# A change to a kernel

A Trainium2 kernel in raw Bass. Each change is traced through the code before it is run; then its result is given, and at the end why.

## The inputs

From the reference program:

~~~python
kernel_name = 'mk_adaln_ffn_d1_seqx_r4_e41378'
_drawn_inputs = setup_inputs
def setup_inputs(seed: int=0):
    np.random.seed(seed)
    _w = jnp.asarray
    def _rec_inputs():
        import jax
        import jax.numpy as jnp
        _rk = jax.random.key(seed)
        x = -7.109e-05 + 0.9999 * jax.random.normal(jax.random.fold_in(_rk, 1), (128, 64, 1024), jnp.float32)
        _lenS = 64 - jax.random.randint(jax.random.fold_in(_rk, 7), (128,), 0, max(1, 64 // 4) + 1, jnp.int32)
        _lenS2 = 64 - jax.random.randint(jax.random.fold_in(_rk, 8), (128,), 0, max(1, 64 // 4) + 1, jnp.int32)
        itok_B_0_15 = jax.random.randint(jax.random.fold_in(_rk, 11), (128,), 0, 16, jnp.int32)
        return (x, itok_B_0_15)
    x, itok_B_0_15 = _rec_inputs()
    def _L0_cond_setup():
        import jax, jax.numpy as jnp
        import numpy as np
        NUM_CONDITIONS = 16
        IN_CH = 64
        OUT_CH = 64
        B = 64
        T = 1024
        key = jax.random.key(seed)
        k_x, k_w, k_c = jax.random.split(key, 3)
        x = jax.random.normal(k_x, (B, IN_CH, T), dtype=jnp.float32)
        bound = float(np.sqrt(6.0 / IN_CH))
        weights = jax.random.uniform(k_w, (NUM_CONDITIONS, IN_CH, OUT_CH), dtype=jnp.float32, minval=-bound, maxval=bound)
        condition = jax.random.randint(k_c, (B,), 0, NUM_CONDITIONS, dtype=jnp.int64)
        return {'x': x, 'weights': weights, 'condition': condition}
    _L0_cond_all = _L0_cond_setup()
    _L0_cond_in = {k: v for k, v in _L0_cond_all.items() if k in ('weights',)}
    del _L0_cond_all
    def _L0_ffn_setup():
        import jax, jax.numpy as jnp
        import numpy as np
        FP8_MAX = 448.0
        EPS = 1e-12
        key = jax.random.key(seed)
        k1, k2 = jax.random.split(key)
        x = jax.random.normal(k1, (4, 512, 1024), dtype=jnp.float32)
        weight = jax.random.normal(k2, (1024, 1024), dtype=jnp.float32) * 0.02
        bias = jnp.zeros((1024,), dtype=jnp.float32)
        return {'x': x, 'weight': weight, 'bias': bias}
    _L0_ffn_all = _L0_ffn_setup()
    _L0_ffn_in = {k: v for k, v in _L0_ffn_all.items() if k in ('weight', 'bias')}
    del _L0_ffn_all
    return {'x': x, 'itok_B_0_15': itok_B_0_15, 'L0_cond_weights': _L0_cond_in['weights'], 'L0_ffn_weight': _L0_ffn_in['weight'], 'L0_ffn_bias': _L0_ffn_in['bias']}
def setup_inputs(seed=0):
    import zlib
    import numpy as np
    out = dict(_drawn_inputs(seed))
    spreads = {'L0_ffn_bias': (0.0, 0.1)}
    factors = {}
    for name, (base, spread) in spreads.items():
        noise = np.random.default_rng([zlib.crc32(name.encode()), seed]).standard_normal(out[name].shape)
        drawn = base * np.exp(spread * noise) if base else spread * noise
        out[name] = jnp.asarray(drawn.astype(out[name].dtype))
    for name, factor in factors.items():
        out[name] = (out[name] * factor).astype(out[name].dtype)
    return out
~~~

## The kernel

This version passes the check below.

~~~python
import concourse.bass as bass
from concourse import mybir
from contextlib import ExitStack
F32 = mybir.dt.float32
F16 = mybir.dt.float16
I16 = mybir.dt.int16
I32 = mybir.dt.int32
ALU = mybir.AluOpType
ACT = mybir.ActivationFunctionType
AX_X = mybir.AxisListType.X
P = 128
BANK = 512
Q_MAX = 448.0
EPS = 1e-12
RING = 8
SELS = 4
SLOTS = 49
TRANSIT = 5
HOLD = 6
def adaln_ffn_kernel(nc: bass.Bass, x, x_half, cond, cond_w, ffn_wt, ffn_b, out):
    B, C, T = x.shape
    D = C
    NCOND = cond_w.shape[1] // D
    _, O = ffn_wt.shape
    PAIRS = B * C // P
    TC = T // P
    HALVES = O // BANK
    GROUPS = PAIRS // SELS
    assert 2 * C == P and NCOND * D == T and T == 2 * BANK and O == HALVES * BANK and TC == 8 and PAIRS == 64
    x_rows = x.rearrange("b c t -> (b c) t")
    out_rows = out.rearrange("b c t -> (b c) t")
    LAST = PAIRS - RING
    PLACED = LAST - 3
    IN_PSUM = (PLACED, PLACED + 1, PAIRS - 1)
    LATE_SPILLS = (46, 47, 48, 49)
    spilled = [13, 17, 21, 22, 26, 29, 30, 33, 35, 38, 39, 42, *LATE_SPILLS]
    flipped = list(range(PLACED - 3, PLACED)) + list(range(LAST - 1, PAIRS - 2))
    copied = [p for p in range(PAIRS) if p not in IN_PSUM]
    kept = [p for p in copied if p not in spilled and p not in flipped]
    N_SPILL = len(spilled)
    assert len(kept) + len(flipped) + len(LATE_SPILLS) == SLOTS and not set(spilled) & set(flipped)
    def copies(p):
        return sum(k <= p for k in copied)
    LAST_SEL = 52
    FLIP_W = 5
    selected = list(range(LAST)) + [PAIRS - 1] + list(range(LAST, PAIRS - 1))
    W_AT = SLOTS - TC
    W_AT_PAIR = (1, 8, 9, 10, 14, 16, 17, 22)
    W_SCALE_AT = 33
    W_GROUP = 9
    def w_max_at(c):
        return 14 + 2 * c
    def w_clip_at(c):
        return 38 + 2 * c
    def w_free_at(c):
        return 38 + 4 * (c // 2)
    def place_first():
        free = [(0, slot, None) for slot in range(RING, W_AT)]
        free += [(w_free_at(c), W_AT + c, PAIRS + c) for c in range(TC)]
        slot_of, before = {}, {}
        for p in range(PLACED):
            taken = min((f for f in free if f[0] <= p), key=lambda f: f[:2])
            free.remove(taken)
            slot_of[p], before[p] = taken[1:]
            if p in spilled:
                free.append((p + HOLD, taken[1], p))
        return slot_of, before
    slot_of, before = place_first()
    def x_slot(p):
        return SLOTS if p == PAIRS - 1 else p % RING
    def y_slot(p):
        return slot_of[p] if p < PLACED else x_slot(p)
    def x_count(p):
        return p // RING + (p % RING > 0)
    order = [IN_PSUM[0], IN_PSUM[1], kept[0], IN_PSUM[2]] + kept[1:] + spilled
    for k, p in enumerate(flipped):
        order.insert(17 + 5 * k, p)
    flip_steps = [order.index(p) for p in flipped]
    IN_TURN = 3
    FLIP_ROUND = 8
    FLIP_TURN = 6
    FLIP_PLACE = 8
    BACKS = 12
    STORES = 16
    in_turn = [n for n in range(PAIRS) if n not in flip_steps]
    def rounds(n):
        return sum(k not in flip_steps for k in range(n + 1))
    BUFFERS = (0, 2, 3, 1)
    FEW = len(BUFFERS)
    def second_pass_slots():
        free, transfers, x_of, back_of, ready = [(-1.0, "spilled", p, y_slot(p)) for p in LATE_SPILLS], [], {}, {}, []
        for n, p in enumerate(order):
            if n in flip_steps:
                free.append((n + 1.0, "turned", n, y_slot(p)))
            elif p in kept and n != FLIP_PLACE:
                free.append((max(n - 1.6, 0.7), "y", n, y_slot(p)))
            transfers.append((n + 2.6, "store", n))
            ready.append((max(n - 7.0, -1.0), "x", n))
        ready += [(17.0 + 2.3 * j, "back", j) for j in range(N_SPILL)]
        for due, kind, n in sorted(ready):
            taken = min(free)
            free.remove(taken)
            at = max(due, taken[0])
            transfers.append((at, kind, n))
            if kind == "x":
                x_of[n] = taken[1:]
                free.append((max(at, n + 2.6) + 3.0, "result", n, taken[3]))
            else:
                back_of[n] = taken[1:]
                step = order.index(spilled[n])
                free.append((step - 1.6, "y", step, taken[3]))
        return x_of, back_of, [t[1:] for t in sorted(transfers)]
    x_of, back_of, transfers = second_pass_slots()
    def x_slot2(n):
        return x_of[n][2]
    def y_slot2(n):
        return back_of[spilled.index(order[n])][2] if order[n] in spilled else y_slot(order[n])
    LAST_PARTS = [slice(0, BANK), slice(BANK, BANK + BANK // 2), slice(BANK + BANK // 2, O)]
    FIRST_PIECES = [(0, 1), (1, 3), (3, TC)]
    with ExitStack() as ctx:
        def sb(name, shape, dt):
            return ctx.enter_context(nc.sbuf_tensor(name, shape, dt))
        def sem(name):
            return ctx.enter_context(nc.semaphore(name))
        slots = sb("slots", [P, SLOTS + 1, T], F32)
        w_qt = sb("w_qt", [P, TC, O], F16)
        w_sel = sb("w_sel", [P, SELS, P], F32)
        x_q = sb("x_q", [P, 2, T], I16)
        cond_in = sb("cond_in", [1, B], I32)
        w_max = sb("w_max", [P, TC], F32)
        y_max = sb("y_max", [P, PAIRS + 1], F32)
        part_max = sb("part_max", [P, 2], F32)
        all_max = sb("all_max", [P, 2], F32)
        scale = sb("scale", [P, 2], F32)
        scal = sb("scal", [P, 3], F32)
        y_dram = nc.dram_tensor("y_dram", [N_SPILL * P, T], F32)
        bias = slots[:, SLOTS, :]
        w_all = slots[:, SLOTS, :].rearrange("p (k d) -> p k d", k=NCOND)
        consts = x_q[:, :, :].rearrange("p b t -> p (b t)").bitcast(F32)
        ident = consts[:, 0:P]
        ones = consts[:, P:2 * P]
        cond_raw = consts[0:1, 2 * P:2 * P + B].bitcast(I32)
        q_places = [x_q[:, 0, :], x_q[:, 1, :], w_sel[:, :, :].rearrange("p q d -> p (q d)").bitcast(I16)]
        flip_place = slots[:, y_slot(order[FLIP_PLACE]), 0:BANK].bitcast(I16)
        w_pair = consts[:, 3 * P:(3 + FLIP_W) * P].rearrange("p (k d) -> p k d", k=FLIP_W)
        def x_q_of(n):
            return q_places[in_turn.index(n) % IN_TURN]
        def staged(k):
            return slots[:, y_slot2(flip_steps[k]), BANK:].bitcast(F16)
        def turned(k):
            return slots[:, y_slot2(flip_steps[k]), 0:BANK].bitcast(F16)
        def w_raw(c):
            return slots[:, W_AT + c, :]
        def w_int(c):
            return w_qt[:, c, :].bitcast(I16)
        ps = ctx.enter_context(nc.psum_tensor("ps", [P, 4, T], F32))
        last_quarter = ps[:, 0, 0:BANK // 2]
        max_rows = [ps[:, buf, 0:P] for buf in (2, 0)]
        unread = [ps[:, buf, BANK:] for buf in (2, 0)]
        def y_at(p):
            return ps[:, 2 + IN_PSUM.index(p) if p in IN_PSUM[:2] else p % 2, :]
        def product_at(n):
            return ps[:, BUFFERS[n % FEW], :]
        s_cond = sem("cond_ready")
        s_wcond = sem("cond_w_loaded")
        s_wload = [sem(f"w_loaded{c}") for c in range(TC)]
        s_xload = [sem(f"x_loaded{r}") for r in range(RING)]
        s_spill = [sem(f"y_spilled{r}") for r in range(TRANSIT)]
        s_xback = [sem(f"x_loaded_again{r}") for r in range(BACKS)]
        s_yback = [sem(f"y_back{r}") for r in range(4)]
        s_stored = [sem(f"out_stored{r}") for r in range(STORES)]
        s_zero = sem("consts_zeroed")
        s_ones = sem("ones_ready")
        s_const = sem("consts_ready")
        s_sel = sem("w_sel_ready")
        s_selfirst = sem("first_pairs_second_block_ready")
        s_bias = sem("bias_loaded")
        s_chain = sem("dve_chain")
        s_part = sem("max_of_each_partition")
        s_rows = sem("max_in_all_rows")
        s_scal = sem("scales_ready")
        s_wint = sem("w_rounded")
        s_wclip = sem("w_clipped")
        s_round = sem("y_rounded")
        s_biased = sem("x_plus_bias_ready")
        s_xq = sem("x_q_ready")
        s_xhalf = {p: [sem(f"x{p}_loaded{h}") for h in range(2)] for p in (0, PAIRS - 1)}
        s_yfirst = sem("last_y_first_half_done")
        s_rfirst = sem("first_pieces_rounded")
        s_xqfirst = sem("first_pieces_of_x_q_ready")
        s_copyfirst = sem("last_copy_first_half_done")
        s_flround = sem("flipped_y_rounded")
        s_flclip = sem("flipped_y_clipped")
        s_turned = [sem(f"flipped_y_turned{k}") for k in range(len(flipped))]
        s_warm = sem("array_kept_busy")
        s_y = sem("y_done")
        s_yred = sem("y_reduced")
        s_ycopy = sem("y_copied")
        s_main = sem("product_done")
        s_fin = sem("out_ready")
        block = ctx.enter_context(nc.Block())
        @block.sync
        def _(sp):
            def load_x(p):
                if p in s_xhalf:
                    for h in range(2):
                        half_t = slice(h * BANK, (h + 1) * BANK)
                        sp.dma_start(slots[:, x_slot(p), half_t], x_rows[p * P:(p + 1) * P, half_t]
                                     ).then_inc(s_xhalf[p][h], 16)
                    return
                rows = x_half[flipped.index(p)] if p in flipped else x_rows[p * P:(p + 1) * P, :]
                sp.dma_start(slots[:, x_slot(p), :], rows).then_inc(s_xload[x_slot(p)], 16)
            def spill(p):
                sp.wait_ge(s_ycopy, 2 + copies(p))
                j = spilled.index(p)
                sp.dma_start(y_dram[j * P:(j + 1) * P, :], slots[:, y_slot(p), :]).then_inc(s_spill[j % TRANSIT], 16)
            sp.dma_start(slots[0:C, SLOTS, :], cond_w).then_inc(s_wcond, 16)
            for p in range(RING):
                load_x(p)
            for p in range(LAST - 1):
                sp.wait_ge(s_y, RING + p + 1)
                load_x(p + RING)
                if p - 1 in spilled and p - 1 not in LATE_SPILLS:
                    spill(p - 1)
                if p in W_AT_PAIR:
                    c = W_AT_PAIR.index(p)
                    sp.dma_start(w_raw(c), ffn_wt[c * P:(c + 1) * P, :]).then_inc(s_wload[c], 16)
            def wait_for_slot(had):
                kind, m, _ = had
                if kind == "y":
                    sp.wait_ge(s_round, rounds(m))
                elif kind == "spilled":
                    j = spilled.index(m)
                    sp.wait_ge(s_yred, 2 + m + 1)
                    sp.wait_ge(s_spill[j % TRANSIT], 16 * (j // TRANSIT + 1))
                elif kind == "turned":
                    sp.wait_ge(s_main, 2 + m + 1)
                else:
                    sp.wait_ge(s_stored[m % STORES], 16 * (m // STORES + 1))
            def load_again(n):
                wait_for_slot(x_of[n])
                sp.dma_start(slots[:, x_slot2(n), :], x_rows[order[n] * P:(order[n] + 1) * P, :]
                             ).then_inc(s_xback[n % BACKS], 16)
            def store(n):
                sp.wait_ge(s_fin, FEW + n + 1)
                sp.dma_start(out_rows[order[n] * P:(order[n] + 1) * P, :], slots[:, x_slot2(n), :]
                             ).then_inc(s_stored[n % STORES], 16)
            def y_back(j):
                wait_for_slot(back_of[j])
                sp.dma_start(slots[:, back_of[j][2], :], y_dram[j * P:(j + 1) * P, :]).then_inc(s_yback[j % 4], 16)
            sp.wait_ge(s_sel, PAIRS)
            load_x(PAIRS - 1)
            for p in LATE_SPILLS:
                spill(p)
            for kind, n in transfers[:len(LATE_SPILLS)]:
                load_again(n)
            sp.wait_ge(s_y, RING + PAIRS)
            sp.dma_start(bias, ffn_b.rearrange("(a o) -> a o", a=1).broadcast_to([P, O])).then_inc(s_bias, 16)
            for kind, n in transfers[len(LATE_SPILLS):]:
                if kind == "x":
                    load_again(n)
                elif kind == "back":
                    y_back(n)
                elif n < PAIRS - 1:
                    store(n)
            for k, part in enumerate(LAST_PARTS):
                sp.wait_ge(s_fin, FEW + PAIRS + k)
                sp.dma_start(out_rows[order[PAIRS - 1] * P:(order[PAIRS - 1] + 1) * P, part],
                             slots[:, x_slot2(PAIRS - 1), part]).then_inc(s_stored[STORES - 1], 16)
            for r in range(STORES):
                sp.wait_ge(s_stored[r], 16 * (PAIRS // STORES + (r == STORES - 1) * (len(LAST_PARTS) - 1)))
        @block.gpsimd
        def _(pool):
            pool.memset(w_sel[:, :, :], 0.0).then_inc(s_zero, 1)
            pool.memset(ident, 0.0).then_inc(s_zero, 1)
            pool.wait_ge(s_zero, 2)
            pool.affine_select(out=ident, in_=ident, compare_op=ALU.not_equal, fill=1.0, base=0,
                               pattern=[[-1, P]], channel_multiplier=1).then_inc(s_const, 1)
            def place_w(p, h):
                cols = slice(h * D, (h + 1) * D)
                if p in flipped:
                    return slice(0, P), w_pair[:, flipped.index(p) % FLIP_W, cols]
                rows = slice(h * C, (h + 1) * C)
                return rows, w_sel[rows, p % SELS, cols]
            def indices(pairs):
                _, idx = nc.values_load_multi_w_load_instructions(
                    cond_in[0:1, bass.ds(pairs * 4, 4)], engines=[mybir.EngineType.Pool], min_val=0, max_val=NCOND - 1,
                    skip_runtime_bounds_check_because="cond_in is clamped to the table's range")
                return idx
            def take(p, idx, batches=range(2)):
                for h in batches:
                    rows, place = place_w(p, h)
                    last = pool.tensor_copy(place, w_all[rows, bass.ds(idx[2 * (p % 2) + h], 1), :]
                                            .rearrange("p a d -> p (a d)"))
                last.then_inc(s_sel, 1)
            def select(group, first=False, chunks=()):
                for q in range(SELS):
                    if q % 2 == 0:
                        idx = indices(group * (SELS // 2) + q // 2)
                    if first and q < 2:
                        pool.wait_ge(s_wcond, 16 + q)
                    pool.wait_ge(s_y, group * SELS + (RING - SELS + q + 1))
                    p = group * SELS + q
                    if chunks and (p in flipped) != (p - 1 in flipped):
                        pool.wait_ge(s_sel, p)
                    take(p if chunks else q, idx, range(1 if first and q == 0 else 2))
                    if chunks and q % 2 == 1:
                        pool.wait_ge(s_sel, group * SELS + q + 1)
                        if chunks[0] == 0 and q == 1:
                            pool.wait_ge(s_scal, 1)
                        round_w(chunks[q // 2])
                        pool.wait_ge(s_wint, 1 + chunks[q // 2] + 1)
            def round_w(c):
                pool.wait_ge(s_wint, 1 + c)
                pool.tensor_scalar(w_int(c), w_raw(c), scal[:, 0:1], 0.0, ALU.mult, ALU.add).then_inc(s_wint, 1)
            pool.wait_ge(s_const, 1)
            pool.wait_ge(s_cond, 17)
            select(0, first=True)
            with pool.Fori(1, W_GROUP) as group:
                select(group)
            pool.sem_inc(s_wint, 1)
            for k in range(TC // 2):
                select(W_GROUP + k, chunks=(2 * k, 2 * k + 1))
            for p in selected[LAST_SEL:]:
                idx = indices(p // 2)
                done = selected.index(p)
                if (p in flipped) != (selected[done - 1] in flipped):
                    pool.wait_ge(s_sel, done)
                if p in flipped:
                    k = flipped.index(p)
                    if k >= FLIP_W:
                        pool.wait_ge(s_y, RING + flipped[k - FLIP_W] + 1)
                else:
                    user = max(n for n in range(p) if n % SELS == p % SELS and n not in flipped)
                    pool.wait_ge(s_y, RING + user + 1)
                take(p, idx)
        @block.tensor
        def _(pe):
            pe.sem_inc(s_y, RING)
            pe.sem_inc(s_main, 2)
            def spread_max(col):
                pe.wait_ge(s_part, col + 1)
                pe.matmul(max_rows[col], part_max[:, col:col + 1].broadcast_to([P, P]), ident, start=True, stop=True
                          ).then_inc(s_rows, 1)
            def keep_busy(count):
                for _ in range(count):
                    last = pe.matmul(unread[1], w_qt[:, 0, 0:P], w_qt[:, 0, BANK:], start=True, stop=True)
                return last
            def y_of(p):
                pe.wait_ge(s_sel, selected.index(p) + 1)
                if p == 0:
                    pe.wait_ge(s_selfirst, 1)
                if p in copied or p == PAIRS - 1:
                    pe.wait_ge(s_ycopy, copies(p - 1) + 1)
                elif p == IN_PSUM[0]:
                    pe.wait_ge(s_scal, 1)
                if p not in s_xhalf:
                    pe.wait_ge(s_xload[x_slot(p)], 16 * x_count(p))
                if p in flipped:
                    for g in range(2):
                        for h in range(2):
                            rows, cols = slice(g * C, (g + 1) * C), slice(h * D, (h + 1) * D)
                            last = pe.matmul(y_at(p)[cols, g * BANK:(g + 1) * BANK], w_pair[rows, flipped.index(p) % FLIP_W, cols],
                                             slots[rows, x_slot(p), h * BANK:(h + 1) * BANK], start=True, stop=True,
                                             tile_position=(g * C, h * D))
                    last.then_inc(s_y, 1)
                    return
                for c in range(TC):
                    if p in s_xhalf and c % (TC // 2) == 0:
                        pe.wait_ge(s_xhalf[p][c // (TC // 2)], 16)
                    last = pe.matmul(y_at(p)[:, c * P:(c + 1) * P], slots[:, x_slot(p), c * P:(c + 1) * P],
                                     w_sel[:, p % SELS, :], start=True, stop=True)
                    if p == PAIRS - 1 and c == TC // 2 - 1:
                        last.then_inc(s_yfirst, 1)
                last.then_inc(s_y, 1)
            pe.wait_ge(s_ones, 1)
            for _ in range(9):
                pe.matmul(unread[0][:, 0:P], ones, ones, start=True, stop=True)
            pe.wait_ge(s_const, 1)
            for p in range(PAIRS - 1):
                if p == W_SCALE_AT:
                    spread_max(0)
                y_of(p)
            pe.wait_ge(s_wclip, TC)
            y_of(PAIRS - 1)
            pe.wait_ge(s_yred, 2 + PAIRS - 1)
            pe.wait_ge(s_copyfirst, 1)
            keep_busy(3)
            pe.wait_ge(s_ycopy, 2 + len(copied))
            spread_max(1)
            keep_busy(6).then_inc(s_warm, 1)
            def product_half(n, half, c, weights):
                half_out = slice(half * BANK, (half + 1) * BANK)
                return pe.matmul(product_at(n)[:, half_out], weights[:, c * P:(c + 1) * P].bitcast(F16),
                                 w_qt[:, c, half_out], start=(c == 0), stop=(c == TC - 1))
            def product_waits(n):
                pe.wait_ge(s_fin, n + 1)
                if n in flip_steps:
                    pe.wait_ge(s_turned[flip_steps.index(n)], 16)
                else:
                    pe.wait_ge(s_xq, rounds(n))
            def product(n):
                product_waits(n)
                weights = turned(flip_steps.index(n)) if n in flip_steps else x_q_of(n)
                for c in range(TC):
                    for half in range(HALVES):
                        last = product_half(n, half, c, weights)
                last.then_inc(s_main, 1)
            pe.wait_ge(s_warm, 1)
            for c in range(TC):
                for k, (first, end) in enumerate(FIRST_PIECES):
                    if c == first and end < TC:
                        pe.wait_ge(s_xqfirst, k + 1)
                    if c == first and end == TC:
                        pe.wait_ge(s_xq, 1)
                for half in range(HALVES):
                    last = product_half(0, half, c, x_q_of(0))
            last.then_inc(s_main, 1)
            for n in range(1, PAIRS - 1):
                product(n)
            product_waits(PAIRS - 1)
            for c in range(TC):
                last = product_half(PAIRS - 1, 0, c, x_q_of(PAIRS - 1))
            last.then_inc(s_main, 1)
            for part, bank in zip(LAST_PARTS[1:], (product_at(PAIRS - 1)[:, LAST_PARTS[1]], last_quarter)):
                if bank is last_quarter:
                    pe.wait_ge(s_fin, FEW + PAIRS - 3)
                for c in range(TC):
                    last = pe.matmul(bank, x_q_of(PAIRS - 1)[:, c * P:(c + 1) * P].bitcast(F16),
                                     w_qt[:, c, part], start=(c == 0), stop=(c == TC - 1))
                last.then_inc(s_main, 1)
        @block.scalar
        def _(act):
            act.dma_start(cond_raw, cond.rearrange("(a b) -> a b", a=1)).then_inc(s_cond, 16)
            act.sem_inc(s_ycopy, 2)
            for p in copied:
                slot = y_slot(p)
                gone = before.get(p)
                if gone in spilled:
                    j = spilled.index(gone)
                    act.wait_ge(s_spill[j % TRANSIT], 16 * (j // TRANSIT + 1))
                    act.wait_ge(s_yred, 2 + gone + 1)
                elif gone is not None:
                    act.wait_ge(s_wint, 1 + gone - PAIRS + 1)
                if p == copied[-1]:
                    act.wait_ge(s_yred, 2 + p + 1)
                else:
                    act.wait_ge(s_y, RING + p + 1)
                if p == copied[-1]:
                    act.activation(slots[:, slot, BANK:], y_at(p)[:, BANK:], ACT.Copy).then_inc(s_copyfirst, 1)
                    act.activation(slots[:, slot, 0:BANK], y_at(p)[:, 0:BANK], ACT.Copy).then_inc(s_ycopy, 1)
                else:
                    act.activation(slots[:, slot, :], y_at(p), ACT.Copy).then_inc(s_ycopy, 1)
            def round_y(n, y):
                i = in_turn.index(n)
                if i >= IN_TURN:
                    act.wait_ge(s_main, 2 + in_turn[i - IN_TURN] + 1)
                act.activation(x_q_of(n), y, ACT.Copy, scale=scal[:, 1:2]).then_inc(s_round, 1)
            act.wait_ge(s_scal, 2)
            for n in range(PAIRS):
                if n == 0:
                    for first, end in FIRST_PIECES:
                        piece = slice(first * P, end * P)
                        act.activation(x_q[:, 0, piece], y_at(order[0])[:, piece], ACT.Copy, scale=scal[:, 1:2]
                                       ).then_inc(s_round if end == TC else s_rfirst, 1)
                elif order[n] in IN_PSUM:
                    round_y(n, y_at(order[n]))
                elif n not in flip_steps:
                    if order[n] in spilled:
                        j = spilled.index(order[n])
                        act.wait_ge(s_yback[j % 4], 16 * (j // 4 + 1))
                    round_y(n, slots[:, y_slot2(n), :])
                if n + FLIP_ROUND in flip_steps:
                    k = flip_steps.index(n + FLIP_ROUND)
                    act.wait_ge(s_round, rounds(FLIP_PLACE))
                    if k > 0:
                        act.wait_ge(s_flclip, k)
                    act.activation(flip_place, slots[:, y_slot2(flip_steps[k]), :], ACT.Copy, scale=scal[:, 1:2]
                                   ).then_inc(s_flround, 1)
                if n + FLIP_TURN in flip_steps:
                    k = flip_steps.index(n + FLIP_TURN)
                    act.wait_ge(s_flclip, k + 1)
                    act.dma_start_transpose(turned(k).rearrange("p (c q) -> p c q", c=TC), staged(k)).then_inc(s_turned[k], 16)
        @block.vector
        def _(dve):
            done = [0]
            def link(ins):
                done[0] += 1
                ins.then_inc(s_chain, 1)
                dve.wait_ge(s_chain, done[0])
            def scales(col):
                dve.wait_ge(s_rows, col + 1)
                link(dve.tensor_reduce(all_max[:, col:col + 1], max_rows[col], axis=AX_X, op=ALU.max))
                link(dve.tensor_scalar(scale[:, col:col + 1], all_max[:, col:col + 1], 1.0 / Q_MAX, EPS,
                                       ALU.mult, ALU.max))
                dve.reciprocal(scal[:, col:col + 1], scale[:, col:col + 1]).then_inc(s_scal, 1)
            dve.memset(ones, 1.0).then_inc(s_ones, 1)
            dve.sem_inc(s_yred, 2)
            dve.sem_inc(s_fin, FEW)
            dve.wait_ge(s_cond, 16)
            dve.tensor_scalar(cond_in[:, :], cond_raw, 0.0, float(NCOND - 1), ALU.max, ALU.min).then_inc(s_cond, 1)
            dve.wait_ge(s_cond, 17)
            _, idx = nc.values_load_multi_w_load_instructions(
                cond_in[0:1, 0:2], engines=[mybir.EngineType.DVE], min_val=0, max_val=NCOND - 1,
                skip_runtime_bounds_check_because="cond_in is clamped to the table's range")
            dve.wait_ge(s_zero, 2)
            dve.wait_ge(s_wcond, 16)
            dve.tensor_copy(w_sel[C:P, 0, D:P], w_all[0:C, bass.ds(idx[1], 1), :].rearrange("p a d -> p (a d)")
                            ).then_inc(s_selfirst, 1)
            dve.tensor_copy(slots[C:P, SLOTS, :], slots[0:C, SLOTS, :]).then_inc(s_wcond, 1)
            def reduce_y(p, y):
                dve.tensor_reduce(y_max[:, p:p + 1], y, axis=AX_X, op=ALU.max, apply_absolute_value=True
                                  ).then_inc(s_yred, 1)
            for p in range(PAIRS - 1):
                if p in copied[:-1]:
                    dve.wait_ge(s_ycopy, 2 + copies(p))
                    reduce_y(p, slots[:, y_slot(p), :])
                else:
                    dve.wait_ge(s_y, RING + p + 1)
                    reduce_y(p, y_at(p))
                for c in range(TC):
                    if w_max_at(c) == p:
                        dve.wait_ge(s_wload[c], 16)
                        link(dve.tensor_reduce(w_max[:, c:c + 1], w_raw(c), axis=AX_X, op=ALU.max,
                                               apply_absolute_value=True))
                if p == w_max_at(TC):
                    dve.tensor_reduce(part_max[:, 0:1], w_max[:, :], axis=AX_X, op=ALU.max).then_inc(s_part, 1)
                if p == W_SCALE_AT - 1:
                    scales(0)
                for c in range(TC):
                    if w_clip_at(c) == p:
                        dve.wait_ge(s_wint, 1 + c + 1)
                        dve.tensor_scalar(w_qt[:, c, :], w_int(c), -Q_MAX, Q_MAX, ALU.max, ALU.min
                                          ).then_inc(s_wclip, 1)
            p = IN_PSUM[-1]
            for h in range(2):
                if h == 0:
                    dve.wait_ge(s_yfirst, 1)
                else:
                    dve.wait_ge(s_y, RING + p + 1)
                dve.tensor_reduce(y_max[:, p + h:p + h + 1], y_at(p)[:, h * BANK:(h + 1) * BANK], axis=AX_X,
                                  op=ALU.max, apply_absolute_value=True).then_inc(s_yred, 1)
            dve.wait_ge(s_yred, 2 + PAIRS + 1)
            dve.tensor_reduce(part_max[:, 1:2], y_max[:, :], axis=AX_X, op=ALU.max).then_inc(s_part, 1)
            scales(1)
            dve.tensor_tensor(scal[:, 2:3], scale[:, 0:1], scale[:, 1:2], ALU.mult).then_inc(s_scal, 1)
            dve.wait_ge(s_scal, 3)
            def clip(n):
                if n not in flip_steps:
                    dve.wait_ge(s_round, rounds(n))
                    dve.tensor_scalar(x_q_of(n).bitcast(F16), x_q_of(n), -Q_MAX, Q_MAX, ALU.max, ALU.min
                                      ).then_inc(s_xq, 1)
                if n + FLIP_ROUND in flip_steps:
                    k = flip_steps.index(n + FLIP_ROUND)
                    dve.wait_ge(s_flround, k + 1)
                    dve.tensor_scalar(staged(k), flip_place, -Q_MAX, Q_MAX, ALU.max, ALU.min).then_inc(s_flclip, 1)
            def add_bias(n):
                dve.wait_ge(s_xback[n % BACKS], 16 * (n // BACKS + 1))
                xn = slots[:, x_slot2(n), :]
                dve.tensor_tensor(xn, xn, bias, ALU.add).then_inc(s_biased, 1)
            def finish(n, part=slice(0, O), more=0, product=None):
                dve.wait_ge(s_main, n + 3 + more)
                dve.wait_ge(s_biased, n + 1)
                xn = slots[:, x_slot2(n), part]
                product = product_at(n)[:, part] if product is None else product
                dve.scalar_tensor_tensor(xn, product, scal[:, 2:3], xn, ALU.mult, ALU.add).then_inc(s_fin, 1)
            for k, (first, end) in enumerate(FIRST_PIECES):
                piece = slice(first * P, end * P)
                if end == TC:
                    dve.wait_ge(s_round, 1)
                else:
                    dve.wait_ge(s_rfirst, k + 1)
                dve.tensor_scalar(x_q[:, 0, piece].bitcast(F16), x_q[:, 0, piece], -Q_MAX, Q_MAX, ALU.max, ALU.min
                                  ).then_inc(s_xq if end == TC else s_xqfirst, 1)
            for n in range(1, FEW):
                clip(n)
            dve.wait_ge(s_bias, 16)
            LATE = 3
            for n in range(PAIRS - 1):
                if n < LATE:
                    clip(n + 4)
                    add_bias(n)
                    finish(n)
                    continue
                if n == LATE:
                    add_bias(n)
                elif n + 3 < PAIRS:
                    clip(n + 3)
                finish(n)
                if n < PAIRS - 3:
                    add_bias(n + 1)
                elif n == PAIRS - 3:
                    add_bias(PAIRS - 2)
                    add_bias(PAIRS - 1)
            for k, part in enumerate(LAST_PARTS):
                finish(PAIRS - 1, part, k, last_quarter if k == 2 else None)
def kernel(x, itok_B_0_15, L0_cond_weights, L0_ffn_weight, L0_ffn_bias):
    import numpy as np
    import concourse.bacc as bacc
    from concourse.bass_utils import run_bass_kernel_spmd
    by_c = np.asarray(L0_cond_weights).transpose(1, 0, 2).reshape(L0_cond_weights.shape[1], -1)
    pairs = np.asarray(x).reshape(-1, 2, x.shape[1], 2, x.shape[2] // 2)[[50, 51, 52, 55, 56, 57, 58, 59, 60, 61]]
    x_half = pairs.transpose(0, 3, 2, 1, 4).reshape(len(pairs), 2 * x.shape[1], x.shape[2])
    inputs = {"x": x, "x_half": x_half, "cond": itok_B_0_15, "cond_w": by_c,
              "ffn_wt": np.asarray(L0_ffn_weight).T, "ffn_b": L0_ffn_bias}
    nc = bacc.Bacc("TRN2", target_bir_lowering=False, num_devices=1, dynamic_dma_scratch_size=512)
    arrays, args = {}, []
    for name, a in inputs.items():
        a = np.ascontiguousarray(a)
        arrays[f"in_{name}"] = a
        args.append(nc.dram_tensor(f"in_{name}", a.shape, mybir.dt.from_np(a.dtype), kind="ExternalInput").ap())
    out = nc.dram_tensor("out", arrays["in_x"].shape, F32, kind="ExternalOutput").ap()
    adaln_ffn_kernel(nc, *args, out)
    result = run_bass_kernel_spmd(nc, [arrays], core_ids=[0])
    return result.results[0]["out"]
~~~

## The check

Each version is built for the chip and then run in the instruction-level simulator with its race detector on. The run must end, and the outputs must be finite and agree with the reference within bounds. A version can fail by a data race, a semaphore race, a deadlock, NaN or inf, wrong values, a read of memory that it has not written, or a refusal by the build. The simulator fills memory that was never written with NaN and refuses most reads of bytes that still belong to an earlier tile. The race detector takes semaphore waits and drains, with what follows from them, as order. Queue order serves between TensorE's matmuls and transposes, except in the row-tile case below; on another engine it does not order a compute instruction's write after an earlier compute instruction's read, whatever the distance. It also counts as data races, when nothing orders them, two engines on one PSUM bank and 32-partition quadrant, reads included; two matmuls from different row tiles of one tiling mode into one bank and quadrant; and two Pool instructions in which different Q7 cores both read or both write the same 16 partitions, the cores being counted from each operand's start partition. A wait on an engine's compute instruction covers its earlier compute instructions. Most reads of SBUF or PSUM bytes last written under another tensor's name are refused, padding included.

## Change 1, to the kernel above

~~~diff
--- before.py
+++ after.py
@@ -94,7 +94,6 @@
                 free.append((n + 1.0, "turned", n, y_slot(p)))
             elif p in kept and n != FLIP_PLACE:
                 free.append((max(n - 1.6, 0.7), "y", n, y_slot(p)))
-            transfers.append((n + 2.6, "store", n))
             ready.append((max(n - 7.0, -1.0), "x", n))
         ready += [(17.0 + 2.3 * j, "back", j) for j in range(N_SPILL)]
         for due, kind, n in sorted(ready):
@@ -239,12 +238,10 @@
                     sp.wait_ge(s_stored[m % STORES], 16 * (m // STORES + 1))
             def load_again(n):
                 wait_for_slot(x_of[n])
+                if n >= BACKS:
+                    sp.wait_ge(s_biased, n - BACKS + 1)
                 sp.dma_start(slots[:, x_slot2(n), :], x_rows[order[n] * P:(order[n] + 1) * P, :]
                              ).then_inc(s_xback[n % BACKS], 16)
-            def store(n):
-                sp.wait_ge(s_fin, FEW + n + 1)
-                sp.dma_start(out_rows[order[n] * P:(order[n] + 1) * P, :], slots[:, x_slot2(n), :]
-                             ).then_inc(s_stored[n % STORES], 16)
             def y_back(j):
                 wait_for_slot(back_of[j])
                 sp.dma_start(slots[:, back_of[j][2], :], y_dram[j * P:(j + 1) * P, :]).then_inc(s_yback[j % 4], 16)
@@ -259,10 +256,8 @@
             for kind, n in transfers[len(LATE_SPILLS):]:
                 if kind == "x":
                     load_again(n)
-                elif kind == "back":
+                else:
                     y_back(n)
-                elif n < PAIRS - 1:
-                    store(n)
             for k, part in enumerate(LAST_PARTS):
                 sp.wait_ge(s_fin, FEW + PAIRS + k)
                 sp.dma_start(out_rows[order[PAIRS - 1] * P:(order[PAIRS - 1] + 1) * P, part],
@@ -456,6 +451,10 @@
                 if i >= IN_TURN:
                     act.wait_ge(s_main, 2 + in_turn[i - IN_TURN] + 1)
                 act.activation(x_q_of(n), y, ACT.Copy, scale=scal[:, 1:2]).then_inc(s_round, 1)
+            def store(n):
+                act.wait_ge(s_fin, FEW + n + 1)
+                act.dma_start(out_rows[order[n] * P:(order[n] + 1) * P, :], slots[:, x_slot2(n), :]
+                              ).then_inc(s_stored[n % STORES], 16)
             act.wait_ge(s_scal, 2)
             for n in range(PAIRS):
                 if n == 0:
@@ -481,6 +480,10 @@
                     k = flip_steps.index(n + FLIP_TURN)
                     act.wait_ge(s_flclip, k + 1)
                     act.dma_start_transpose(turned(k).rearrange("p (c q) -> p c q", c=TC), staged(k)).then_inc(s_turned[k], 16)
+                if n >= FEW:
+                    store(n - FEW)
+            for n in range(PAIRS - FEW, PAIRS - 1):
+                store(n)
         @block.vector
         def _(dve):
             done = [0]
~~~

### Trace

1. The diff, in order.
 - `second_pass_slots`: the "store" entries leave `transfers`; slot choices (`free`, `x_of`, `back_of`) are untouched.
 - `load_again`: for n >= 12, SP adds a wait `s_biased >= n - 11`; the SP `store` is removed.
 - SP loop: only "x" and "back" remain.
 - ACT gains `store(n)`: wait `s_fin >= 5 + n`, a DMA from `slots` to `out_rows`, and an increment of `s_stored[n % 16]`.
 - ACT calls `store(n - 4)` at the end of each iteration n >= 4, then stores 60, 61 and 62.

2. Operands. `out_rows` and an SBUF slot are legal for a DMA from ACT; ACT already issues DMAs. The copy is F32 to F32 with no cast. Stores 0 to 59 are in the loop, 60 to 62 follow it, and step 63 stays on SP in three parts. No row is missed or written twice.

3. Is `transfers[:4]` still four loads? The entries at -1.0 are x0 to x3, on the four late-spill slots. x4 takes y of step 2 at 0.7. The first four are unchanged.

4. Can ACT block itself? `store(0)` at iteration 4 waits `s_fin >= 5`. `finish(0)` follows `clip(4)`, which needs `rounds(4)`, issued earlier in that iteration. `store(1)` and `store(2)` need `clip(5)` and `clip(6)`, likewise issued. `store(3)` at iteration 7 needs nothing beyond those. A middle trip: `store(36)` at iteration 40 needs `finish(36)` after `clip(39)`. If `clip` also serves a flip through `n + FLIP_ROUND`, its `s_flround` instruction was issued in iteration 39. A flipped product at step s needs the transpose of iteration s - 6, ahead of the store. Last: `finish(62)` needs no new rounding beyond step 63, and the loop has ended. It closes.

5. Can SP and ACT form a cycle? x5 takes y4, x8 takes y7, and x9 is the first to take a result, result 0. `store(0)` needs x0 and rounding through step 4, which needs no spilled y. The spilled steps run from 44 to 63, and `y_back(j)` stands at 17 + 2.3j. The load that waits for store m stands at m + 5.6 or later. ACT needs y backs through step m + 4: for j = 15, 51.5 is before 64.6. For j = 0, 17 is before 45.6. No cycle.

6. Can the new `s_biased` wait block? x12 wants `s_biased >= 1`: `add_bias(0)`, with x0 already loaded. x63 wants 52: `add_bias(51)`, after `finish(50)` and rounding through 53. Step 53 is spilled j = 7, standing at 33.1, while x63 stands at 56. It closes.

7. `s_xback` with 12 semaphores. Load 12 shares number 0 with load 0. The removed `s_fin` waits separated them; the new wait requires `add_bias(n - 12)`, which follows its own wait. No increment of load n meets the earlier wait.

8. `s_yback` with 4 semaphores. ACT waits >= 16 for j = 0 at step 44, with backs 4 and 8 possibly issued. Could 4 or 8 meet it? ACT has passed a store at iteration 43, hence `add_bias(39)` and load 39, which stands at 32 on SP, after back 0 at 17 and back 4 at 26.2. A wait on it covers the earlier ones in the check's order. For j = 11, at 42.3, step 58 knows load 53, at 46. The fourth use of each semaphore waits for its full total. The removed SP store waits were not what ordered these.

9. `s_stored` with 16 semaphores, now crossing engines. Is `store(m + 16)` ordered with SP's wait for m? Counting slots, result 21 becomes free at 26.6 but is taken only near 35, after x37 at 30. ACT can therefore issue `store(37)` while SP still waits `s_stored[5] >= 32` for store 21. This is a real concurrency that did not exist before. The Trainium skill's DMA page says completion is not FIFO per issuing engine and warns of two DMAs in flight on one semaphore.

10. Is anything else between stores 21 and 37? Store 21 is issued at ACT iteration 25. At iteration 26 ACT issues the transpose for flip step 32. PE waits `s_turned` before product 32, and `store(37)` needs `finish(37)`, so that transpose is complete. If a wait for the transpose covers the earlier DMAs of the ACT queue, store 21 precedes store 37, and only 21 brings the count to 32. In general, a transpose is needed at an iteration from m + 5 to m + 10. They stand at 11, 16, ..., 56, so every m from 1 to 46 has one. For m = 0, SP's wait sits at x9, ahead of x16 and so ahead of store 16. The order holds by this chain, though it rests on coverage between DMAs of the ACT queue.

11. `s_stored[15]` takes ACT stores 15, 31, 47 and SP's three last parts. Any SP wait for <= 48 comes before the last parts in program order; the final wait is 16 * (4 + 2) = 96, all six. The other semaphores end at 64 with four stores each.

12. Slot reuse. A load over a result waits `s_stored`; over a rounded y, `s_round`; over a turned y, `s_main`; over a late spill, `s_spill` and `s_yred`. None relied on a removed `s_fin` wait. The store's read is ordered after `finish` by `s_fin`.

13. Weighing. Deadlock is excluded by steps 4 to 6, and values and slots are unchanged. The riskiest access is `store(m + 16)` on ACT beside SP's pending wait for m. The line that closes it is PE's `pe.wait_ge(s_turned[...], 16)` between the two stores. If the detector does not extend coverage to those DMAs, a semaphore race is the failure. The forecast is a pass with real doubt.

Verdict before the run: it passes the check (chance of passing: 58 in 100).

### Result

The version passed the check. It also gave the right result on a Trainium2 chip.

## Why change 1 passed

A near version failed with a semaphore race:

~~~text
SemaphoreRace: SP (I-266) increments semaphore 133:x_loaded_again10 from 16 to 32 and is not ordered after DVE (I-3991)'s wait for it >= 16, which can be met by SP (I-242) (incremented it to 16) and also by this update: on hardware the wait may pass after either.
~~~

From that version to this one:

~~~diff
--- before.py
+++ after.py
@@ -239,4 +239,6 @@
             def load_again(n):
                 wait_for_slot(x_of[n])
+                if n >= BACKS:
+                    sp.wait_ge(s_biased, n - BACKS + 1)
                 sp.dma_start(slots[:, x_slot2(n), :], x_rows[order[n] * P:(order[n] + 1) * P, :]
                              ).then_inc(s_xback[n % BACKS], 16)
~~~

The change moves the stores to ACT, and with them go SP's waits `sp.wait_ge(s_fin, FEW + n + 1)`. Those had also kept SP's loads behind DVE: load 22 stands at 15.0 in `transfers`, store 12 at 14.6. Only `wait_for_slot` would remain, and it protects a slot, not the semaphore `s_xback[n % BACKS]`.

By recount, load 22 takes the slot of result 7. Load 21 waits for the rounding of step 14, which ACT issues after `store(9)`. SP thus knows `finish(9)`, but `add_bias(10)` comes after it. The near version's message fits exactly: `x_loaded_again10` goes from 16 to 32 unordered after DVE's wait for >= 16. The pair is likely loads 10 and 22.

The added `sp.wait_ge(s_biased, n - BACKS + 1)` asks for 11 at n = 22. That count is reached when `add_bias(10)` completes, hence after its wait. It does this for every n >= 12. The deciding rule is in the message: the later increment must be ordered after a wait that it could also meet, or after the increments which that wait counts. The Trainium skill's DMA page gives the chip's side: two DMAs in flight on one semaphore can fill the count before the earlier has landed.

The trace in hindsight. The forecast was right. Step 7 decided it: it named the 12 shared semaphores, the lost `s_fin` separation and the wait on `add_bias(n - 12)`. Recounts agree: flip steps 17 to 62 by fives, spilled steps from 44, `y_back(15)` at 51.5, x9 on result 0, 96 on `s_stored[15]`. Step 13 put its doubt on `s_stored`, on whether the detector carries coverage between ACT's DMAs. The pass settles that the checker reports no race there, though not by which chain. Step 10's chain through the transposes rests on coverage between DMAs of the ACT queue; the right result on the chip does not prove that completion order.

To carry over. When DMA stores move to another engine's queue, list what their waits also ordered on the old queue, and check each semaphore shared in rotation by the remaining loads: load n needs a wait showing that the consumer passed its wait for the previous load on that semaphore, or that the previous load has completed, unless the consumer's wait is already met by loads that it knows complete, as for `s_yback` in step 8.
